# A change to a kernel

A Trainium2 kernel in raw Bass. Each change is traced through the code before it is run; then its result is given, and at the end why.

## The inputs

From the reference program:

~~~python
kernel_name = 'mk_xattn_ffn_d1_seqx_r4_dc12c7'
~~~

The reference program's inputs, by name, type and shape:

~~~text
x: float32 [16, 256, 512]
ctx_2048: float32 [16, 256, 512]
L0_xattn_Wq: float32 [512, 2048]
L0_xattn_Wk: float32 [512, 2048]
L0_xattn_Wv: float32 [512, 2048]
L0_xattn_Wo: float32 [2048, 512]
L0_ffn_w_gate: float32 [2048, 512]
L0_ffn_w_up: float32 [2048, 512]
L0_ffn_w_down: float32 [512, 2048]
~~~

## The kernel

This version passes the check below. Parts that the changes do not touch are left out, as marked.

~~~python
import numpy as np
import concourse.bass as bass
from concourse import mybir
from contextlib import ExitStack
F32 = mybir.dt.float32
F16 = mybir.dt.float16
BF16 = mybir.dt.bfloat16
FP8 = mybir.dt.float8e4
I32 = mybir.dt.int32
ALU = mybir.AluOpType
ACT = mybir.ActivationFunctionType
AX_X = mybir.AxisListType.X
P = 128
B, S, D, H, HD, I = 16, 256, 512, 16, 128, 2048
BLOCK = 32
NBLK = D // BLOCK
KC = D // P
QUAD = 4
NQ = B * H // QUAD
QPB = H // QUAD
ROWS = S // QPB
TILES = B * S // P
CHUNKS = I // 512
FFN_TILES = 48
FFN_FROM, FFN_TO = QPB, QPB + FFN_TILES
PAIRS = 2 * TILES
WCHUNK = 8192
PIECE = 1024
PIECES = WCHUNK // PIECE
SLOTS = 4
EARLY = PIECES - QUAD
QK_AT, V_AT, O_AT = (0, 3, 4, 7), (1, 5), (2, 6)
X_SCALE, W_SCALE, V_SCALE, P_SCALE, C_SCALE = 8.0, 128.0, 8.0, 4096.0, 16.0
QK_OUT = HD ** -0.25 / (X_SCALE * W_SCALE)
V_OUT = V_SCALE / (X_SCALE * W_SCALE)
C_OUT = C_SCALE / (P_SCALE * V_SCALE)
O_OUT = 1.0 / (C_SCALE * W_SCALE)
EXP_MASK = 0x7F800000
TINY = 2.0 ** -100
PARTS = ((0, 0), (0, 1), (1, 0))
def build(nc, xq, kvt, wattn, wffn, xtok, out):
    xqs = nc.dram_tensor("x_scratch", (TILES, P, D), BF16, kind="Internal").ap()
    wqs = nc.dram_tensor("ffn_scratch", (FFN_TILES, P, 4 * P), BF16, kind="Internal").ap()
    ctx = ExitStack()
    with ctx:
        def sb(name, cols, dt, rows=P):
            return ctx.enter_context(nc.sbuf_tensor(name, [rows, cols], dt))
        def bank(name):
            return ctx.enter_context(nc.psum_tensor(name, [P, 512], F32))
        def sem(name):
            return ctx.enter_context(nc.semaphore(name))
        wall = sb("attn_weights", QPB * 2 * WCHUNK, F16)
        xT = sb("xT", 2 * 2 * KC * 2 * P, F16)
        kvT = sb("kvT", 2 * 2 * KC * 2 * P, F16)
        qk = sb("qk", 2 * 512, F16)
        prob = sb("prob", 512, F32)
        psplit = sb("psplit", 2 * 2 * 2 * 256, F16)
        probT = sb("probT", 2 * 512, F16)
        vbuf = sb("vbuf", 2 * 2 * 2 * 256, F16)
        cbuf = sb("cbuf", QUAD * 2 * 256, F16)
        acc = sb("acc", 2 * 2 * D, F32)
# ... lines 62 to 71 left out
        rsum = sb("rsum", 2, F32)
        rrec = sb("rrec", 2, F32)
        wsrc = sb("ffn_w", 512, F32)
        wy = sb("ffn_y", 512, F32)
# ... lines 76 to 98 left out
        def carve(cols, dt=F32):
            at = places[0]
            places[0] += cols * mybir.dt.size(dt) // 4
            assert places[0] <= WCHUNK
            t = space[:, at:places[0]]
            return t if dt == F32 else t.bitcast(dt)
        sil = carve(2 * 512)
        inter = carve(4 * 512)
# ... lines 107 to 113 left out
        FW = 2 * 2 * WCHUNK
        fw = wall[:, FW:FW + FFN_TILES * 512].bitcast(BF16)
        bS, bQK, bC, bV, bPT, bO, bX, bW = [bank(n) for n in
                                            ("b_s", "b_qk", "b_c", "b_v", "b_pt", "b_o", "b_x", "b_w")]
        pW = bPT[:, 0:256].bitcast(BF16)
        o_bank = [bO, bW]
        gate = [bPT, bQK]
        up = [bX, bV]
        first_bank = [bX, bW]
        names = """waited ident_ready zeroed first_x_loaded first_kv_loaded
            first_stats first_aggr first_step first_rstd first_xn first_tr first_hi first_kv_hi first_lo
            stage_loaded0 stage_loaded1 stage_loaded2 stage_loaded3 piece_hi piece_lo_even piece_lo_odd
            x_loaded kv_loaded stats_done aggr_done rstd_step rstd_done xn_ready x_tr x_hi x_lo kv_hi kv_lo
            s_done max_done exp_done sum_scaled rec_done
            qk_done qk_hi qk_lo c_done c_hi c_lo v_done v_hi v_lo p_hi p_lo pt_loaded o_done o_added
            acc_loaded x1_stored
            ffn_loaded ffn_amax ffn_pow ffn_scale ffn_inv ffn_y ffn_exp ffn_magic ffn_add ffn_sub ffn_clip ffn_q
            ffn_tr ffn_moved ffn_stored gate_up_resident down_resident
            t_stats t_aggr t_step t_rstd t_xn x_amax_done x_pow_done x_scale_done x_inv_done x_round x_clip x_q
            xq_stored xqT_loaded0 xqT_loaded1
            gu_done silu_done inner_done i_amax_done i_pow_done i_inv_done i_scale_done i_round_a i_round_b i_clip i_q
            iqT_loaded0 iqT_loaded1 iqT_loaded2 iqT_loaded3 down_done d_moved out_stored0 out_stored1"""
        sm = {n: sem(n) for n in names.split()}
        sm["first_loaded"] = [sem(f"first_loaded{pc}") for pc in range(PIECES)]
        block = ctx.enter_context(nc.Block())
        def wait_apart(eng, name, value):
            eng.wait_ge(sm[name], value)
            eng.sem_inc(sm["waited"], 1)
        def par_tile(buf, n):
            return buf[:, bass.ds((n & 4) * 512, 2048)].rearrange("p (t c h f) -> p t c h f", t=2, c=KC, h=2)
        def prep_slot(buf, m, part):
            v = buf[:, :].rearrange("p (u c h z f) -> p u z h c f", u=4, c=KC, h=2, z=2)
            return v[:, bass.ds((m >> 1) & 3, 1), bass.ds(m & 1, 1), part, :, :].rearrange("p u z c f -> p (u z c) f")
        def attn_w(n, part, off, size):
            return wall[:, bass.ds((n & 3) * (2 * WCHUNK) + part * WCHUNK + off, size)]
        def piece(chunk, pc, part):
            return wall[:, bass.ds(chunk * (2 * WCHUNK) + part * WCHUNK + pc * PIECE, PIECE)]
        def wait_split(eng, chunk, pc):
            eng.wait_ge(sm["piece_lo_odd" if pc % 2 else "piece_lo_even"], chunk * (PIECES // 2) + pc // 2 + 1)
        def staged(chunk, pc):
            if isinstance(chunk, int) and chunk == 0:
                return first_stage[:, pc * PIECE:(pc + 1) * PIECE]
            return stages[pc % SLOTS]
        def first_slot(buf, tile_, part):
            return buf[:, tile_ * 1024:(tile_ + 1) * 1024].rearrange("p (c h f) -> p h c f", c=KC, h=2)[:, part]
        def first_kv(m):
            return first_kv_rows[:, m * KC * ROWS:(m + 1) * KC * ROWS].rearrange("p (c f) -> p c f", c=KC)
        def half(buf, part, size=512):
            return buf[:, part * size:(part + 1) * size]
        def by_block(t):
            return t.rearrange("p (b e) -> p b e", e=BLOCK)
        def spread(t):
            return t[:, :, None].to_broadcast([P, t.shape[1], BLOCK])
        def p_part(k, q, part):
            at = (k % 2) * 1024 + q * 512 + part * 256
            return psplit[:, at:at + 256]
        @block.sync
        def _(eng):
            def load_piece(g, slot):
                eng.dma_start(stages[slot],
                              wattn[bass.ds(g, 1), :, :].rearrange("g p f -> p (g f)")
                              ).then_inc(sm[f"stage_loaded{slot}"], 16)
# ... lines 176 to 183 left out
            def transpose_p(i, half_):
                wait_apart(eng, "p_lo", i + 1)
                wait_apart(eng, "c_done", i + 1)
                eng.dma_start_transpose(probT[:, :].rearrange("p (j f) -> p j f", j=8),
                                        half(psplit, half_, 1024)).then_inc(sm["pt_loaded"], 16)
            def reload(g):
                eng.wait_ge(sm["piece_lo_odd" if g % 2 else "piece_lo_even"], g // 2 + 1)
                load_piece(g + SLOTS, g % SLOTS)
            def load_ffn(w):
                eng.dma_start(wsrc[:, :], wffn[bass.ds(w, 1), :, :].rearrange("g p f -> p (g f)")
                              ).then_inc(sm["ffn_loaded"], 16)
            def store_ffn(w):
                eng.wait_ge(sm["ffn_moved"], w + 1)
                eng.dma_start(wqs[bass.ds(w, 1), :, :].rearrange("g p f -> p (g f)"), wt[:, :]
                              ).then_inc(sm["ffn_stored"], 16)
            def ffn_quad(n, store=True, load=True):
                for k in range(QUAD):
                    transpose_p(4 * n + k, k % 2)
                    if store and k == 0:
                        store_ffn(n - FFN_FROM - 1)
                    if load and k == 1:
                        w = n - FFN_FROM
                        eng.wait_ge(sm["ffn_y"], w + 1)
                        load_ffn(w + 1)
# ... lines 208 to 223 left out
            def load_x_tile(t, at):
                if not isinstance(t, int) or t >= 2:
                    wait_apart(eng, "gu_done", 4 * (t - 1))
                wait_apart(eng, "xq_stored", 16 * (t + 1))
                eng.dma_start_transpose(half(xqT, at).rearrange("p (c f) -> p c f", c=KC),
                                        xqs[bass.ds(t, 1), :, :].rearrange("g p f -> p (g f)")
                                        ).then_inc(sm[f"xqT_loaded{at}"], 16)
            def transpose_inner(v, at):
                wait_apart(eng, "i_q", v + 1)
                if not isinstance(v, int) or v >= 4:
                    wait_apart(eng, "down_done", v - 3)
                eng.dma_start_transpose(half(iqT, at, 1024).rearrange("p (j f) -> p j f", j=8),
                                        half(iq, at % 2, 1024)).then_inc(sm[f"iqT_loaded{at}"], 16)
            def tile(t, at, more=True):
                if more:
                    load_x_tile(t + 1, 1 - at)
                for h in range(2):
                    transpose_inner(2 * t + h, 2 * at + h)
# ... lines 242 to 251 left out
        def _(eng):
# ... lines 253 to 262 left out
            def load_x(r):
                eng.dma_start(xrow[:, :], xq[bass.ds((r + QPB) & (NQ - 1), 1), :, :].rearrange("g p f -> p (g f)")
                              ).then_inc(sm["x_loaded"], 16)
            def load_kv(r):
                eng.dma_start(kvrow[:, :], kvt[bass.ds((r + QPB) & (NQ - 1), 1), :, :].rearrange("g p f -> p (g f)")
                              ).then_inc(sm["kv_loaded"], 16)
            def rstd(rows, width, aggr, step, done, m):
                def then(ins, k):
                    ins.then_inc(sm[step], 1)
                    wait_apart(eng, step, 5 * m + k)
# ... lines 273 to 282 left out
            def split_piece(chunk, pc):
                wait_apart(eng, "piece_hi", chunk * PIECES + pc + 1)
                eng.tensor_tensor(piece(chunk, pc, 1), staged(chunk, pc), piece(chunk, pc, 0), ALU.subtract
                                  ).then_inc(sm["piece_lo_odd"], 1)
            def prep(r):
                rstd(ROWS, 1, "aggr_done", "rstd_step", "rstd_done", r)
                wait_apart(eng, "xn_ready", r + 1)
                load_x(r + 1)
                split = 0 if not isinstance(r, int) or r >= QPB else QUAD // 2 if r == QPB - 1 else QUAD
                for k in range(QUAD):
                    if k == 2:
                        wait_apart(eng, "kv_lo", r + 1)
                        load_kv(r + 1)
                    if k < split:
                        g = EARLY + 2 * k + 1
                        split_piece(r + g // PIECES, g % PIECES)
            def round_ffn(w):
                eng.wait_ge(sm["ffn_magic"], w + 1)
                eng.tensor_tensor(wr, wy[:, :], wc, ALU.add).then_inc(sm["ffn_add"], 1)
                eng.wait_ge(sm["ffn_add"], w + 1)
                eng.tensor_tensor(wr, wr, wc, ALU.subtract).then_inc(sm["ffn_sub"], 1)
                wait_apart(eng, "ffn_sub", w + 1)
                eng.tensor_scalar(wr, wr, 6.0, -6.0, ALU.min, ALU.max).then_inc(sm["ffn_clip"], 1)
                eng.wait_ge(sm["ffn_clip"], w + 1)
                eng.wait_ge(sm["ffn_tr"], w)
                eng.tensor_tensor(by_block(wb[:, :]), by_block(wr), spread(ws), ALU.mult).then_inc(sm["ffn_q"], 1)
            def tile_rstd(b):
                def then(ins, k):
                    ins.then_inc(sm["t_step"], 1)
                    wait_apart(eng, "t_step", 5 * b + k)
# ... lines 313 to 321 left out
            def x_round(t, j):
                wait_apart(eng, "x_inv_done", t + 1)
                if not isinstance(t, int) or t > 0:
                    wait_apart(eng, "x_clip", t)
                eng.tensor_tensor(by_block(x8), by_block(half(xn, j)), spread(x_inv), ALU.mult, saturate=False
                                  ).then_inc(sm["x_round"], 1)
            def x_rescale(t):
                wait_apart(eng, "x_clip", t + 1)
                wait_apart(eng, "x_scale_done", t + 1)
                eng.tensor_tensor(by_block(xq_b), by_block(xq_b), spread(x_scale), ALU.mult).then_inc(sm["x_q"], 1)
                wait_apart(eng, "x_q", t + 1)
                eng.dma_start(xqs[bass.ds(t, 1), :, :].rearrange("g p f -> p (g f)"), xq_b
                              ).then_inc(sm["xq_stored"], 16)
            def store_x1(b, slot):
                wait_apart(eng, "o_added", 2 * (b + 1))
                eng.dma_start(out[bass.ds(2 * b, 2), :, :].rearrange("t p d -> p t d"), slot
                              ).then_inc(sm["x1_stored"], 16)
            def batch(s, ffn=False, more=True, prepare=True):
                slot = acc[:, bass.ds((s & 1) * 2 * D, 2 * D)].rearrange("p (t d) -> p t d", t=2)
                first_s = isinstance(s, int) and s == 0
# ... lines 342 to 375 left out
            with eng.Fori(13, 15) as s:
                batch(s)
            batch(B - 1, more=False, prepare=False)
            x_rescale(2 * B - 3)
            store_x1(B - 1, acc[:, 0:2 * D].rearrange("p (t d) -> p t d", t=2))
            def round_b(v, h):
                wait_apart(eng, "i_inv_done", v + 1)
                if not isinstance(v, int) or v >= 2:
                    wait_apart(eng, "i_clip", v - 1)
                eng.tensor_tensor(by_block(half(i8, 2 * h + 1)), by_block(half(inter, 2 * h + 1)),
                                  spread(i_inv[:, NBLK:2 * NBLK]), ALU.mult, saturate=False
                                  ).then_inc(sm["i_round_b"], 1)
            def rescale(v, h):
                wait_apart(eng, "i_clip", v + 1)
                wait_apart(eng, "i_scale_done", v + 1)
                q = half(iq, h, 1024)
                eng.tensor_tensor(by_block(q), by_block(q), spread(i_scale), ALU.mult).then_inc(sm["i_q"], 1)
            def add_out(t, at):
                wait_apart(eng, "d_moved", t + 1)
                eng.dma_start(out[bass.ds(t, 1), :, :].rearrange("g p f -> p (g f)"), half(dsum, at),
                              accum_op=ALU.add).then_inc(sm[f"out_stored{at}"], 16)
# ... lines 397 to 427 left out
        def _(eng):
            def hi(dst, src, scale, ready, value, done):
                eng.wait_ge(sm[ready], value)
                eng.activation(dst, src, ACT.Copy, scale=scale).then_inc(sm[done], 1)
            def split_piece(chunk, pc):
                if isinstance(chunk, int) and chunk == 0:
                    eng.wait_ge(sm["first_loaded"][pc], 16)
                else:
                    eng.wait_ge(sm[f"stage_loaded{pc % SLOTS}"],
                                16 * ((chunk - 1) * (PIECES // SLOTS) + pc // SLOTS + 1))
                last = eng.activation(piece(chunk, pc, 0), staged(chunk, pc), ACT.Copy, scale=W_SCALE)
                if pc % 2:
                    last = eng.activation(staged(chunk, pc), staged(chunk, pc), ACT.Copy, scale=W_SCALE)
                last.then_inc(sm["piece_hi"], 1)
            def x_prep(m):
                hi(prep_slot(xT, m + QPB, 0), bX[:, 0:KC * ROWS].rearrange("p (c f) -> p c f", c=KC), X_SCALE,
                   "x_tr", m + 1, "x_hi")
            def kv_prep(m):
                hi(prep_slot(kvT, m + QPB, 0), kvrow[:, :].rearrange("p (c f) -> p c f", c=KC), X_SCALE,
                   "kv_loaded", 16 * (m + 1), "kv_hi")
            def quad(n, front=True, split=0, ffn=False, prepare=True):
                for k in range(QUAD):
                    i = 4 * n + k
                    if front or k == 0:
                        eng.wait_ge(sm["max_done"], i + 1)
                        eng.wait_ge(sm["p_lo"], i)
                        for q in range(2):
                            last = eng.activation(half(prob, q, 256), half(bS, q, 256), ACT.Exp,
                                                  bias=nmax[:, q:q + 1], scale=1.0, accum_out=rsum[:, q:q + 1])
                        last.then_inc(sm["exp_done"], 1)
                        if not isinstance(n, int) or i >= 2:
                            eng.wait_ge(sm["pt_loaded"], 16 * (i - 1))
                        eng.wait_ge(sm["rec_done"], i + 1)
                        for q in range(2):
                            last = eng.activation(p_part(k, q, 0), half(prob, q, 256), ACT.Copy, scale=rrec[:, q:q + 1])
                        last.then_inc(sm["p_hi"], 1)
                    if front:
                        hi(half(qk, 0), bQK[:, :], QK_OUT, "qk_done", i + 1, "qk_hi")
                    if front or k < 2:
                        hi(half(cbuf, 2 * ((k + 2) % 4), 256), bC[:, 0:256], C_OUT, "c_done", i + 1, "c_hi")
                    if front:
                        hi(half(vbuf, 2 * k, 256), bV[:, 0:256], V_OUT, "v_done", i + 1, "v_hi")
                    if prepare and k == 1:
                        kv_prep(n)
                    if prepare and k == 2:
                        x_prep(n)
                    if ffn and k == 0:
                        w = n - FFN_FROM - 1
                        eng.wait_ge(sm["ffn_tr"], w + 1)
                        if not isinstance(w, int) or w > 0:
                            eng.wait_ge(sm["ffn_stored"], 16 * w)
                        eng.activation(wt[:, :], pW, ACT.Copy).then_inc(sm["ffn_moved"], 1)
                    if isinstance(n, int) and n == NQ and k == 0:
                        eng.preload_act_table(ACT.Silu)
                        silu(0, 0)
                        silu(0, 1)
                    if k < split:
                        for g in (EARLY + 2 * k, EARLY + 2 * k + 1):
                            split_piece(n + g // PIECES, g % PIECES)
            def load_resident(w0, w1, quads, done):
                eng.wait_ge(sm["v_done"], 4 * quads)
                eng.wait_ge(sm["o_done"], 4 * quads)
                eng.dma_start(fw[:, w0 * 512:w1 * 512].rearrange("p (w f) -> p w f", w=w1 - w0),
                              wqs[w0:w1].rearrange("w p f -> p w f")).then_inc(sm[done], 16)
            def silu(t, k):
                u = 4 * t + k
                eng.wait_ge(sm["gu_done"], u + 1)
                if not isinstance(t, int) or u >= 2:
                    eng.wait_ge(sm["inner_done"], u - 1)
                eng.activation(half(sil, k % 2), gate[k % 2][:, :], ACT.Silu).then_inc(sm["silu_done"], 1)
            eng.preload_act_table(ACT.Exp)
            split_piece(0, 0)
            for m in range(QPB):
                hi(prep_slot(kvT, m, 0), first_kv(m), X_SCALE, "first_kv_loaded", 16, "first_kv_hi")
            split_piece(0, 1)
            for tile_ in range(2):
                hi(first_slot(xT, tile_, 0), first_bank[tile_][:, :].rearrange("p (c f) -> p c f", c=KC), X_SCALE,
                   "first_tr", tile_ + 1, "first_hi")
            for pc in range(2, EARLY):
# ... lines 507 to 511 left out
            quad(FFN_FROM)
            quad(FFN_FROM + 1, ffn=True)
            with eng.Fori(FFN_FROM + 2, FFN_TO + 1) as n:
                quad(n, ffn=True)
            with eng.Fori(FFN_TO + 1, NQ - 4) as n:
                quad(n)
            for n in range(NQ - 4, NQ - 1):
                quad(n, prepare=False)
            eng.wait_ge(sm["ffn_stored"], 16 * FFN_TILES)
            load_resident(0, 32, NQ - 1, "gate_up_resident")
            quad(NQ - 1, prepare=False)
            load_resident(32, FFN_TILES, NQ, "down_resident")
            quad(NQ, front=False, prepare=False)
            def move_down(t, at):
                eng.wait_ge(sm["down_done"], 2 * t + 2)
                if not isinstance(t, int) or t >= 2:
                    eng.wait_ge(sm[f"out_stored{at}"], 8 * (t - at))
                eng.activation(half(dsum, at), o_bank[at][:, :], ACT.Copy).then_inc(sm["d_moved"], 1)
            def scale(v):
                eng.wait_ge(sm["i_pow_done"], v + 1)
                if not isinstance(v, int) or v > 0:
                    eng.wait_ge(sm["i_q"], v)
                eng.activation(i_scale, i_pow, ACT.Copy, scale=16.0).then_inc(sm["i_scale_done"], 1)
            def tile(t, at, begun=0, out_=True):
                for h in range(2):
                    for k in (2 * h, 2 * h + 1):
                        if k >= begun:
                            silu(t, k)
                    if out_ and h == 0:
                        move_down(t - 2, at)
                    scale(2 * t + h)
            tile(0, 0, begun=2, out_=False)
            tile(1, 1, out_=False)
# ... lines 545 to 552 left out
        def _(eng):
            eng.wait_ge(sm["ident_ready"], 6)
            def lo(dst, src, hi_part, scale, ready, value, done):
                eng.wait_ge(sm[ready], value)
                eng.scalar_tensor_tensor(out=dst, in0=src, scalar=scale, in1=hi_part,
                                         op0=ALU.mult, op1=ALU.subtract).then_inc(sm[done], 1)
            def split_piece(chunk, pc):
                g = chunk * PIECES + pc
                lo(piece(chunk, pc, 1), staged(chunk, pc), piece(chunk, pc, 0),
                   W_SCALE, "piece_hi", g + 1, "piece_lo_even")
            def x_stats(m):
                eng.wait_ge(sm["x_loaded"], 16 * (m + 1))
                eng.bn_stats(stat[0:ROWS, 0:6], xrow[:, :]).then_inc(sm["stats_done"], 1)
                wait_apart(eng, "stats_done", m + 1)
                eng.bn_aggr(mv[0:ROWS, 0:2], stat[0:ROWS, 0:6]).then_inc(sm["aggr_done"], 1)
            def apply(dst, src, rows, tile_=0):
                return eng.tensor_scalar(dst, src, mv[0:rows, 2 * tile_:2 * tile_ + 1], rs[0:rows, tile_:tile_ + 1],
                                         ALU.subtract, ALU.mult)
            def x_apply(m):
                eng.wait_ge(sm["x_tr"], m)
                eng.wait_ge(sm["rstd_done"], m + 1)
                apply(xnorm[:, :], xrow[:, :], ROWS).then_inc(sm["xn_ready"], 1)
            def x_lo(m):
                lo(prep_slot(xT, m + QPB, 1), bX[:, 0:KC * ROWS].rearrange("p (c f) -> p c f", c=KC),
                   prep_slot(xT, m + QPB, 0), X_SCALE, "x_hi", m + 1, "x_lo")
            def kv_lo(m):
                lo(prep_slot(kvT, m + QPB, 1), kvrow[:, :].rearrange("p (c f) -> p c f", c=KC),
                   prep_slot(kvT, m + QPB, 0), X_SCALE, "kv_hi", m + 1, "kv_lo")
            def ffn_scales(w):
                eng.wait_ge(sm["ffn_loaded"], 16 * (w + 1))
                eng.tensor_reduce(wa[:, :], by_block(wsrc[:, :]), AX_X, ALU.max, apply_absolute_value=True
                                  ).then_inc(sm["ffn_amax"], 1)
                scales(wa[:, :], wp[:, :], ws[:, :], wi[:, :], w, 0.25, "ffn_amax", "ffn_pow", "ffn_scale", "ffn_inv",
                       ffn_free=w)
            def scales(a, p, s, inv, m, factor, amax, pw, scale, inverse, ffn_free=None):
                eng.wait_ge(sm[amax], m + 1)
                eng.tensor_scalar(p.bitcast(I32), a.bitcast(I32), EXP_MASK, None, ALU.bitwise_and
                                  ).then_inc(sm[pw], 1)
                eng.wait_ge(sm[pw], m + 1)
                if ffn_free is not None:
                    eng.wait_ge(sm["ffn_q"], ffn_free)
                eng.tensor_scalar(s, p, TINY, factor, ALU.max, ALU.mult).then_inc(sm[scale], 1)
                eng.wait_ge(sm[scale], m + 1)
                eng.tensor_scalar(inv.bitcast(I32), s.bitcast(I32), -1.0, float(254 << 23), ALU.mult, ALU.add
                                  ).then_inc(sm[inverse], 1)
                wait_apart(eng, inverse, m + 1)
            def ffn_y(w):
                eng.wait_ge(sm["ffn_q"], w)
                eng.tensor_tensor(by_block(wy[:, :]), by_block(wsrc[:, :]), spread(wi), ALU.mult).then_inc(sm["ffn_y"], 1)
                eng.wait_ge(sm["ffn_y"], w + 1)
                eng.tensor_scalar(wc.bitcast(I32), wy[:, :].bitcast(I32), EXP_MASK, None, ALU.bitwise_and
                                  ).then_inc(sm["ffn_exp"], 1)
                eng.wait_ge(sm["ffn_exp"], w + 1)
                eng.tensor_scalar(wc, wc, 1.0, 1.5 * 2.0 ** 22, ALU.max, ALU.mult
                                  ).then_inc(sm["ffn_magic"], 1)
            def inner(t, k):
                v = 2 * t + k // 2
                eng.wait_ge(sm["silu_done"], 4 * t + k + 1)
                if not isinstance(t, int) or v >= 2:
                    eng.wait_ge(sm["i_round_b"], v - 1)
                eng.tensor_tensor(half(inter, k), up[k % 2][:, :], half(sil, k % 2), ALU.mult
                                  ).then_inc(sm["inner_done"], 1)
            def x1_stats(b, j):
                wait_apart(eng, "o_added", 2 * (b + 1))
                eng.bn_stats(tstat[:, 6 * j:6 * j + 6], acc[:, bass.ds(((b + 1) & 1) * (2 * D) + j * D, D)]
                             ).then_inc(sm["t_stats"], 1)
            def x1_aggr(b):
                wait_apart(eng, "t_stats", 2 * (b + 1))
                for j in range(2):
                    last = eng.bn_aggr(tmv[:, 2 * j:2 * j + 2], tstat[:, 6 * j:6 * j + 6])
                last.then_inc(sm["t_aggr"], 1)
            def x1_apply(b, j):
                t = 2 * b + j
                eng.wait_ge(sm["t_rstd"], b + 1)
                if not isinstance(b, int) or b > 0:
                    wait_apart(eng, "x_round", t - 1)
                eng.tensor_scalar(half(xn, j), acc[:, bass.ds(((b + 1) & 1) * (2 * D) + j * D, D)],
                                  tmv[:, 2 * j:2 * j + 1], trs[:, j:j + 1], ALU.subtract, ALU.mult
                                  ).then_inc(sm["t_xn"], 1)
            def x_reduce(t, j):
                eng.wait_ge(sm["t_xn"], t + 1)
                eng.tensor_reduce(x_amax, by_block(half(xn, j)), AX_X, ALU.max, apply_absolute_value=True
                                  ).then_inc(sm["x_amax_done"], 1)
            def x_scales(t):
                if not isinstance(t, int) or t > 0:
                    wait_apart(eng, "x_q", t)
                powers_of(x_amax, x_pow, "x_amax_done", t, "x_pow_done")
                inverse_of(x_pow, x_inv, "x_pow_done", t, "x_inv_done")
                eng.tensor_scalar(x_scale, x_pow, 16.0, None, ALU.mult).then_inc(sm["x_scale_done"], 1)
            def x_clip(t):
                eng.wait_ge(sm["x_round"], t + 1)
                if not isinstance(t, int) or t > 0:
                    wait_apart(eng, "xq_stored", 16 * t)
                eng.tensor_scalar(xq_b, x8, 7.5 / 64, -7.5 / 64, ALU.min, ALU.max).then_inc(sm["x_clip"], 1)
            def powers_of(amax, pw, ready, m, done):
                eng.wait_ge(sm[ready], m + 1)
                eng.tensor_scalar(pw.bitcast(I32), amax.bitcast(I32), EXP_MASK, None, ALU.bitwise_and
                                  ).then_inc(sm[done], 1)
            def inverse_of(pw, inv, ready, m, done):
                eng.wait_ge(sm[ready], m + 1)
                eng.tensor_scalar(inv.bitcast(I32), pw.bitcast(I32), -1.0, float(250 << 23), ALU.mult, ALU.add
                                  ).then_inc(sm[done], 1)
# ... lines 655 to 669 left out
                    x_scales(2 * b + 1)
                if q == 4 and k == 3:
                    x_clip(2 * b + 1)
            def quad(n, front=True, split=0, ffn=False, prepare=True, s=0, q=0):
                w = n - FFN_FROM
                ends = q == QPB
                for k in range(QUAD):
                    i = 4 * n + k
                    if front or k == 0:
                        eng.wait_ge(sm["s_done"], i + 1)
                        eng.tensor_reduce(nmax[:, :], bS[:, :].rearrange("p (q f) -> p q f", q=2), AX_X, ALU.max,
                                          negate=True).then_inc(sm["max_done"], 1)
                    if front or k == 0:
                        eng.wait_ge(sm["exp_done"], i + 1)
                        eng.tensor_scalar(rsum[:, :], rsum[:, :], 1.0 / P_SCALE, None, ALU.mult
                                          ).then_inc(sm["sum_scaled"], 1)
                        eng.wait_ge(sm["sum_scaled"], i + 1)
                        eng.reciprocal(rrec[:, :], rsum[:, :]).then_inc(sm["rec_done"], 1)
                        eng.wait_ge(sm["p_hi"], i + 1)
                        for z in range(2):
                            last = eng.scalar_tensor_tensor(
                                out=p_part(k, z, 1), in0=half(prob, z, 256), scalar=rrec[:, z:z + 1],
                                in1=p_part(k, z, 0), op0=ALU.mult, op1=ALU.subtract)
                        last.then_inc(sm["p_lo"], 1)
                    if front:
                        lo(half(qk, 1), bQK[:, :], half(qk, 0), QK_OUT, "qk_hi", i + 1, "qk_lo")
                    if front or k < 2:
                        at = 2 * ((k + 2) % 4)
                        lo(half(cbuf, at + 1, 256), bC[:, 0:256], half(cbuf, at, 256), C_OUT, "c_hi", i + 1, "c_lo")
                    if front:
                        lo(half(vbuf, 2 * k + 1, 256), bV[:, 0:256], half(vbuf, 2 * k, 256), V_OUT,
                           "v_hi", i + 1, "v_lo")
                    if prepare and k == 0:
                        x_stats(n)
                    if ffn and k == 0:
                        ffn_scales(w)
                    if prepare and k == 1:
                        x_apply(n)
                        kv_lo(n)
                    if ffn and k == 1:
                        ffn_y(w)
                    if prepare and k == 2:
                        x_lo(n)
                    if isinstance(n, int) and n == NQ and k == 0:
                        inner(0, 0)
                        inner(0, 1)
                    if ends and k >= 2:
                        eng.wait_ge(sm["o_done"], i + 1)
                        if k == 2:
                            eng.wait_ge(sm["acc_loaded"], 16 * (s + 1))
                        a = acc[:, bass.ds(((s + 1) & 1) * (2 * D) + (k % 2) * D, D)]
                        eng.scalar_tensor_tensor(out=a, in0=o_bank[k % 2][:, :], scalar=O_OUT, in1=a, op0=ALU.mult,
                                                 op1=ALU.add).then_inc(sm["o_added"], 1)
                    if q and (not isinstance(s, int) or s > 0):
                        x1_step(s - 1, q, k)
                    if k < split:
                        g = EARLY + 2 * k
                        split_piece(n + g // PIECES, g % PIECES)
# ... lines 728 to 738 left out
            for m in range(QPB):
                lo(prep_slot(kvT, m, 1), first_kv(m), prep_slot(kvT, m, 0), X_SCALE,
                   "first_kv_hi", m + 1, "first_lo")
            for tile_ in range(2):
                lo(first_slot(xT, tile_, 1), first_bank[tile_][:, :].rearrange("p (c f) -> p c f", c=KC),
                   first_slot(xT, tile_, 0), X_SCALE, "first_hi", tile_ + 1, "first_lo")
            for pc in range(2, EARLY, 2):
# ... lines 746 to 749 left out
            quad(QPB - 1, split=QUAD // 2)
            quad(FFN_FROM, ffn=True, s=0, q=QPB)
            for q in range(1, QPB + 1):
                quad(QPB + q, ffn=True, s=1, q=q)
            with eng.Fori(2, FFN_TILES // QPB) as s:
                for q in range(1, QPB + 1):
                    quad(QPB * s + q, ffn=True, s=s, q=q)
            for n in range(FFN_TILES + 1, NQ + 1):
                s = (n - 1) // QPB
                quad(n, front=(n < NQ), ffn=(n < FFN_TO), prepare=(n < NQ - 4), s=s, q=n - QPB * s)
            def reduce(v, h):
                eng.wait_ge(sm["inner_done"], 2 * v + 2)
                eng.tensor_reduce(i_amax, by_block(half(inter, h, 1024)), AX_X, ALU.max, apply_absolute_value=True
                                  ).then_inc(sm["i_amax_done"], 1)
            def scales(v):
                if not isinstance(v, int) or v > 0:
                    wait_apart(eng, "i_scale_done", v)
                powers_of(i_amax, i_pow, "i_amax_done", v, "i_pow_done")
                inverse_of(i_pow, i_inv, "i_pow_done", v, "i_inv_done")
            def round_a(v, h):
                wait_apart(eng, "i_inv_done", v + 1)
                eng.tensor_tensor(by_block(half(i8, 2 * h)), by_block(half(inter, 2 * h)), spread(i_inv[:, 0:NBLK]),
                                  ALU.mult, saturate=False).then_inc(sm["i_round_a"], 1)
            def clip(t, at, h):
                v = 2 * t + h
                eng.wait_ge(sm["i_round_a"], v + 1)
                wait_apart(eng, "i_round_b", v + 1)
                if not isinstance(t, int) or t >= 1:
                    wait_apart(eng, f"iqT_loaded{2 * (1 - at) + h}", 8 * (t - 1 - (1 - at)) + 16)
                eng.tensor_scalar(half(iq, h, 1024), half(i8, h, 1024), 7.5 / 64, -7.5 / 64, ALU.min, ALU.max
                                  ).then_inc(sm["i_clip"], 1)
            def tile(t, at, begun=0, last_batch=False):
# ... lines 782 to 815 left out
        def _(eng):
            eng.wait_ge(sm["ident_ready"], 6)
            eng.wait_ge(sm["zeroed"], 3)
            def product(out, pairs):
                for a, (l, r) in enumerate(pairs):
                    last = eng.matmul(out, l, r, start=(a == 0), stop=(a == len(pairs) - 1))
                return last
            def x_transpose(m):
                eng.wait_ge(sm["xn_ready"], m + 1)
                wait_apart(eng, "x_lo", m)
                for c in range(KC):
                    last = eng.transpose(bX[:, c * ROWS:(c + 1) * ROWS], xnorm[:, c * P:(c + 1) * P],
                                         ident[0:ROWS, 0:ROWS])
                last.then_inc(sm["x_tr"], 1)
            def ffn_rhs(tile0, c):
                return (fw[:, tile0 * 512:(tile0 + 4) * 512]
                        .rearrange("p (r c f) -> p r c f", r=4, c=4)[:, :, c, :])
            def gate_up(t, k, at):
                u = 4 * t + k
                if k == 0:
                    eng.wait_ge(sm[f"xqT_loaded{at}"], 8 * (t - at) + 16)
                if not isinstance(t, int) or u >= 2:
                    eng.wait_ge(sm["inner_done"], u - 1)
                for first, dst in ((0, gate), (16, up)):
                    last = product(dst[k % 2][:, :], [
                        (half(xqT, at)[:, c * P:(c + 1) * P], ffn_rhs(first + 4 * k, c)) for c in range(KC)])
                last.then_inc(sm["gu_done"], 1)
            def scores(i):
                eng.wait_ge(sm["qk_lo"], i)
                eng.wait_ge(sm["exp_done"], i)
                for q in range(2):
                    last = product(half(bS, q, 256), [
                        (qk[:, a * 512 + q * P:a * 512 + (q + 1) * P], qk[:, b * 512 + 256:b * 512 + 512])
                        for a, b in PARTS])
                last.then_inc(sm["s_done"], 1)
            def context(i, k):
                eng.wait_ge(sm["pt_loaded"], 16 * i)
                eng.wait_ge(sm["c_lo"], i)
                eng.wait_ge(sm["v_lo"], min(i, 4 * NQ) if isinstance(i, int) else i)
                pair, hh = (1 if k < 2 else 0), k % 2
                last = product(bC[:, 0:256].rearrange("p (q f) -> p q f", q=2), [
                    (vbuf[:, ((pair * 2 + kt) * 2 + a) * 256 + hh * P:((pair * 2 + kt) * 2 + a) * 256 + (hh + 1) * P],
                     probT[:, :].rearrange("p (q a t f) -> p q a t f", q=2, a=2, t=2)[:, :, b, kt, :])
                    for kt in range(2) for a, b in PARTS])
                last.then_inc(sm["c_done"], 1)
            def project(n, k, batch, place, fresh=False):
                if place == 1 and k < 2 and (not isinstance(batch, int) or batch > 0):
                    eng.wait_ge(sm["o_added"], 2 * batch - 1 + k)
                if fresh and k % 2 == 0:
                    wait_split(eng, n, O_AT[k // 2])
                pairs = [
                    (cbuf[:, (s * 2 + a) * 256 + (k % 2) * P:(s * 2 + a) * 256 + (k % 2 + 1) * P],
                     attn_w(n, b, O_AT[s // 2] * PIECE + (s % 2) * 512, 512))
                    for s in (2 * (k // 2), 2 * (k // 2) + 1) for a, b in PARTS]
                for at, (l, r) in enumerate(pairs):
                    last = eng.matmul(o_bank[k % 2][:, :], l, r, start=(place == 1 and k < 2 and at == 0),
                                      stop=(place == 0 and k >= 2 and at == len(pairs) - 1))
                last.then_inc(sm["o_done"], 1)
            def quad(n, fresh=False, ffn=False, prepare=True):
                q = n % QPB if isinstance(n, int) else None
                quad_at(n, (n + QPB - 1) // QPB - 1, q, fresh, ffn, prepare)
            def quad_at(n, batch, place, fresh=False, ffn=False, prepare=True):
                xb, kb = par_tile(xT, n), par_tile(kvT, n)
                for k in range(QUAD):
                    i = 4 * n + k
                    scores(i)
                    if fresh:
                        wait_split(eng, n, QK_AT[k])
                    for which, src in ((0, xb), (1, kb)):
                        last = product(half(bQK, which, 256).rearrange("p (t f) -> p t f", t=2), [
                            (attn_w(n, a, QK_AT[k] * PIECE + (which * KC + c) * P, P), src[:, :, c, b, :])
                            for c in range(KC) for a, b in PARTS])
                    last.then_inc(sm["qk_done"], 1)
                    context(i, k)
                    if fresh and k % 2 == 0:
                        wait_split(eng, n, V_AT[k // 2])
                    last = product(bV[:, 0:256], [
                        (kb[:, k % 2, c, a, :], attn_w(n, b, V_AT[k // 2] * PIECE + c * 256, 256))
                        for c in range(KC) for a, b in PARTS])
                    last.then_inc(sm["v_done"], 1)
                    if prepare and k == 2:
                        x_transpose(n)
                    if ffn and k == 0:
                        w = n - FFN_FROM - 1
                        eng.wait_ge(sm["ffn_q"], w + 1)
                        if not isinstance(w, int) or w > 0:
                            eng.wait_ge(sm["ffn_moved"], w)
                        for c in range(4):
                            last = eng.transpose(pW[:, c * P:(c + 1) * P], wb[:, c * P:(c + 1) * P], identb[:, :])
                        last.then_inc(sm["ffn_tr"], 1)
                    if isinstance(n, int) and n == 0:
                        eng.sem_inc(sm["o_done"], 1)
                    else:
                        project(n, k, batch, place, fresh)
            for tile_ in range(2):
                eng.wait_ge(sm["first_xn"], tile_ + 1)
                for c in range(KC):
                    last = eng.transpose(first_bank[tile_][:, c * P:(c + 1) * P],
                                         first_norm[:, tile_ * D + c * P:tile_ * D + (c + 1) * P], ident[:, :])
                last.then_inc(sm["first_tr"], 1)
            def ready(n):
                eng.wait_ge(sm["x_lo"], n)
                eng.wait_ge(sm["kv_lo"], n)
            eng.wait_ge(sm["first_lo"], QPB + 2)
            quad(0, fresh=True)
            for n in range(1, QPB):
                ready(n)
                quad(n, fresh=True)
            ready(FFN_FROM)
            quad(FFN_FROM)
            for q in range(1, QPB + 1):
                ready(FFN_FROM + q)
                quad(FFN_FROM + q, ffn=True)
            with eng.Fori(2, FFN_TO // QPB) as s:
                for q in range(1, QPB + 1):
                    ready(QPB * s + q)
                    quad_at(QPB * s + q, s, q % QPB, ffn=True)
            for n in range(FFN_TO + 1, NQ):
                if n < NQ - 4:
                    ready(n)
                quad(n, prepare=(n < NQ - 4))
            def down(t, at, h):
                eng.wait_ge(sm[f"iqT_loaded{2 * at + h}"], 8 * (t - at) + 16)
                if h == 0 and (not isinstance(t, int) or t >= 2):
                    eng.wait_ge(sm["d_moved"], t - 1)
                for k in range(2):
                    for c in range(4):
                        from_ = (at * 2 + h) * 1024 + k * 512 + c * P
                        last = eng.matmul(o_bank[at][:, :], iqT[:, from_:from_ + P], ffn_rhs(32 + 4 * (2 * h + k), c),
                                          start=(h == 0 and k == 0 and c == 0), stop=(h == 1 and k == 1 and c == 3))
                last.then_inc(sm["down_done"], 1)
            i = 4 * NQ
            scores(i)
            context(i, 0)
            project(NQ, 0, B - 1, 0)
            project(NQ, 1, B - 1, 0)
            eng.wait_ge(sm["gate_up_resident"], 16)
            eng.wait_ge(sm["ffn_moved"], FFN_TILES)
            eng.wait_ge(sm["x_lo"], NQ - 4)
            gate_up(0, 0, 0)
            gate_up(0, 1, 0)
            context(i + 1, 1)
            eng.wait_ge(sm["c_lo"], i + 2)
            project(NQ, 2, B - 1, 0)
            project(NQ, 3, B - 1, 0)
            def tile(t, at, begun=0):
                for h in range(2):
                    for k in (2 * h, 2 * h + 1):
                        if k >= begun:
                            gate_up(t, k, at)
                    if not isinstance(t, int) or t - 2 + h >= 0:
                        down(t - 2 + h, (at + h) % 2, 1 - h)
            tile(0, 0, begun=2)
            eng.wait_ge(sm["down_resident"], 16)
            eng.wait_ge(sm["o_added"], 2 * B)
            tile(1, 1)
            tile(2, 0)
# ... lines 973 to 979 left out
def kernel(x, ctx_2048, L0_xattn_Wq, L0_xattn_Wk, L0_xattn_Wv, L0_xattn_Wo,
# ... lines 981 to 983 left out
    x, kv = np.asarray(x), np.asarray(ctx_2048)
    xq = x.reshape(NQ, ROWS, D)
    kvt = kv.reshape(NQ, ROWS, KC, P).transpose(0, 3, 2, 1).reshape(NQ, P, KC * ROWS)
    wq = np.asarray(L0_xattn_Wq)
    wk = np.asarray(L0_xattn_Wk)
# ... lines 989 to 1002 left out
    for name, a in arrays.items():
        arrays[name] = a = np.ascontiguousarray(a)
        args.append(nc.dram_tensor(name, a.shape, mybir.dt.from_np(a.dtype), kind="ExternalInput").ap())
    out = nc.dram_tensor("out", (TILES, P, D), F32, kind="ExternalOutput").ap()
# ... lines 1007 to 1010 left out
~~~

## The check

Each version is built for the chip and then run in the instruction-level simulator with its race detector on. The run must end, and the outputs must be finite and agree with the reference within bounds. A version can fail by a data race, a semaphore race, a deadlock, NaN or inf, wrong values, a read of memory that it has not written, or a refusal by the build. The simulator fills memory that was never written with NaN and refuses most reads of bytes that still belong to an earlier tile.

## Change 1, to the kernel above

~~~diff
--- before.py
+++ after.py
@@ -125,7 +125,7 @@
             stage_loaded0 stage_loaded1 stage_loaded2 stage_loaded3 piece_hi piece_lo_even piece_lo_odd
             x_loaded kv_loaded stats_done aggr_done rstd_step rstd_done xn_ready x_tr x_hi x_lo kv_hi kv_lo
             s_done max_done exp_done sum_scaled rec_done
-            qk_done qk_hi qk_lo c_done c_hi c_lo v_done v_hi v_lo p_hi p_lo pt_loaded o_done o_added
+            qk_hi qk_lo c_done c_hi c_lo v_done v_hi v_lo p_hi p_lo pt_loaded o_done o_added
             acc_loaded x1_stored
             ffn_loaded ffn_amax ffn_pow ffn_scale ffn_inv ffn_y ffn_exp ffn_magic ffn_add ffn_sub ffn_clip ffn_q
             ffn_tr ffn_moved ffn_stored gate_up_resident down_resident
@@ -448,6 +448,8 @@
             def quad(n, front=True, split=0, ffn=False, prepare=True):
                 for k in range(QUAD):
                     i = 4 * n + k
+                    if front:
+                        hi(half(qk, 0), bQK[:, :], QK_OUT, "s_done", i + 1, "qk_hi")
                     if front or k == 0:
                         eng.wait_ge(sm["max_done"], i + 1)
                         eng.wait_ge(sm["p_lo"], i)
@@ -455,19 +457,18 @@
                             last = eng.activation(half(prob, q, 256), half(bS, q, 256), ACT.Exp,
                                                   bias=nmax[:, q:q + 1], scale=1.0, accum_out=rsum[:, q:q + 1])
                         last.then_inc(sm["exp_done"], 1)
+                    if front:
+                        hi(half(vbuf, 2 * k, 256), bV[:, 0:256], V_OUT, "v_done", i + 1, "v_hi")
+                    if front or k == 0:
                         if not isinstance(n, int) or i >= 2:
                             eng.wait_ge(sm["pt_loaded"], 16 * (i - 1))
                         eng.wait_ge(sm["rec_done"], i + 1)
                         for q in range(2):
-                            last = eng.activation(p_part(k, q, 0), half(prob, q, 256), ACT.Copy, scale=rrec[:, q:q + 1])
-                        last.then_inc(sm["p_hi"], 1)
-                    if front:
-                        hi(half(qk, 0), bQK[:, :], QK_OUT, "qk_done", i + 1, "qk_hi")
+                            eng.activation(p_part(k, q, 0), half(prob, q, 256), ACT.Copy, scale=rrec[:, q:q + 1]
+                                           ).then_inc(sm["p_hi"], 1)
                     if front or k < 2:
                         hi(half(cbuf, 2 * ((k + 2) % 4), 256), bC[:, 0:256], C_OUT, "c_done", i + 1, "c_hi")
-                    if front:
-                        hi(half(vbuf, 2 * k, 256), bV[:, 0:256], V_OUT, "v_done", i + 1, "v_hi")
-                    if prepare and k == 1:
+                    if prepare and k == 0:
                         kv_prep(n)
                     if prepare and k == 2:
                         x_prep(n)
@@ -599,6 +600,7 @@
             def ffn_y(w):
                 eng.wait_ge(sm["ffn_q"], w)
                 eng.tensor_tensor(by_block(wy[:, :]), by_block(wsrc[:, :]), spread(wi), ALU.mult).then_inc(sm["ffn_y"], 1)
+            def ffn_magic(w):
                 eng.wait_ge(sm["ffn_y"], w + 1)
                 eng.tensor_scalar(wc.bitcast(I32), wy[:, :].bitcast(I32), EXP_MASK, None, ALU.bitwise_and
                                   ).then_inc(sm["ffn_exp"], 1)
@@ -679,37 +681,41 @@
                         eng.wait_ge(sm["s_done"], i + 1)
                         eng.tensor_reduce(nmax[:, :], bS[:, :].rearrange("p (q f) -> p q f", q=2), AX_X, ALU.max,
                                           negate=True).then_inc(sm["max_done"], 1)
+                    if front:
+                        lo(half(qk, 1), bQK[:, :], half(qk, 0), QK_OUT, "qk_hi", i + 1, "qk_lo")
+                    if prepare and k == 0:
+                        x_stats(n)
+                    if prepare and k == 1:
+                        kv_lo(n)
+                    if ffn and k == 2:
+                        ffn_magic(w)
+                    if prepare and k == 3:
+                        x_lo(n)
                     if front or k == 0:
                         eng.wait_ge(sm["exp_done"], i + 1)
                         eng.tensor_scalar(rsum[:, :], rsum[:, :], 1.0 / P_SCALE, None, ALU.mult
                                           ).then_inc(sm["sum_scaled"], 1)
                         eng.wait_ge(sm["sum_scaled"], i + 1)
                         eng.reciprocal(rrec[:, :], rsum[:, :]).then_inc(sm["rec_done"], 1)
-                        eng.wait_ge(sm["p_hi"], i + 1)
+                    if front:
+                        lo(half(vbuf, 2 * k + 1, 256), bV[:, 0:256], half(vbuf, 2 * k, 256), V_OUT,
+                           "v_hi", i + 1, "v_lo")
+                    if front or k == 0:
                         for z in range(2):
+                            eng.wait_ge(sm["p_hi"], 2 * i + z + 1)
                             last = eng.scalar_tensor_tensor(
                                 out=p_part(k, z, 1), in0=half(prob, z, 256), scalar=rrec[:, z:z + 1],
                                 in1=p_part(k, z, 0), op0=ALU.mult, op1=ALU.subtract)
                         last.then_inc(sm["p_lo"], 1)
-                    if front:
-                        lo(half(qk, 1), bQK[:, :], half(qk, 0), QK_OUT, "qk_hi", i + 1, "qk_lo")
                     if front or k < 2:
                         at = 2 * ((k + 2) % 4)
                         lo(half(cbuf, at + 1, 256), bC[:, 0:256], half(cbuf, at, 256), C_OUT, "c_hi", i + 1, "c_lo")
-                    if front:
-                        lo(half(vbuf, 2 * k + 1, 256), bV[:, 0:256], half(vbuf, 2 * k, 256), V_OUT,
-                           "v_hi", i + 1, "v_lo")
-                    if prepare and k == 0:
-                        x_stats(n)
                     if ffn and k == 0:
                         ffn_scales(w)
                     if prepare and k == 1:
                         x_apply(n)
-                        kv_lo(n)
                     if ffn and k == 1:
                         ffn_y(w)
-                    if prepare and k == 2:
-                        x_lo(n)
                     if isinstance(n, int) and n == NQ and k == 0:
                         inner(0, 0)
                         inner(0, 1)
@@ -841,7 +847,6 @@
                         (half(xqT, at)[:, c * P:(c + 1) * P], ffn_rhs(first + 4 * k, c)) for c in range(KC)])
                 last.then_inc(sm["gu_done"], 1)
             def scores(i):
-                eng.wait_ge(sm["qk_lo"], i)
                 eng.wait_ge(sm["exp_done"], i)
                 for q in range(2):
                     last = product(half(bS, q, 256), [
@@ -851,7 +856,6 @@
             def context(i, k):
                 eng.wait_ge(sm["pt_loaded"], 16 * i)
                 eng.wait_ge(sm["c_lo"], i)
-                eng.wait_ge(sm["v_lo"], min(i, 4 * NQ) if isinstance(i, int) else i)
                 pair, hh = (1 if k < 2 else 0), k % 2
                 last = product(bC[:, 0:256].rearrange("p (q f) -> p q f", q=2), [
                     (vbuf[:, ((pair * 2 + kt) * 2 + a) * 256 + hh * P:((pair * 2 + kt) * 2 + a) * 256 + (hh + 1) * P],
@@ -878,15 +882,15 @@
                 xb, kb = par_tile(xT, n), par_tile(kvT, n)
                 for k in range(QUAD):
                     i = 4 * n + k
-                    scores(i)
                     if fresh:
                         wait_split(eng, n, QK_AT[k])
+                    eng.wait_ge(sm["qk_lo"], i)
                     for which, src in ((0, xb), (1, kb)):
-                        last = product(half(bQK, which, 256).rearrange("p (t f) -> p t f", t=2), [
+                        product(half(bQK, which, 256).rearrange("p (t f) -> p t f", t=2), [
                             (attn_w(n, a, QK_AT[k] * PIECE + (which * KC + c) * P, P), src[:, :, c, b, :])
                             for c in range(KC) for a, b in PARTS])
-                    last.then_inc(sm["qk_done"], 1)
-                    context(i, k)
+                    scores(i)
+                    eng.wait_ge(sm["v_lo"], i)
                     if fresh and k % 2 == 0:
                         wait_split(eng, n, V_AT[k // 2])
                     last = product(bV[:, 0:256], [
@@ -906,7 +910,9 @@
                     if isinstance(n, int) and n == 0:
                         eng.sem_inc(sm["o_done"], 1)
                     else:
+                        eng.wait_ge(sm["c_lo"], i)
                         project(n, k, batch, place, fresh)
+                    context(i, k)
             for tile_ in range(2):
                 eng.wait_ge(sm["first_xn"], tile_ + 1)
                 for c in range(KC):
@@ -931,7 +937,7 @@
                     ready(QPB * s + q)
                     quad_at(QPB * s + q, s, q % QPB, ffn=True)
             for n in range(FFN_TO + 1, NQ):
-                if n < NQ - 4:
+                if n <= NQ - 4:
                     ready(n)
                 quad(n, prepare=(n < NQ - 4))
             def down(t, at, h):
@@ -945,10 +951,13 @@
                                           start=(h == 0 and k == 0 and c == 0), stop=(h == 1 and k == 1 and c == 3))
                 last.then_inc(sm["down_done"], 1)
             i = 4 * NQ
+            eng.wait_ge(sm["qk_lo"], i)
             scores(i)
-            context(i, 0)
+            eng.wait_ge(sm["c_lo"], i)
             project(NQ, 0, B - 1, 0)
             project(NQ, 1, B - 1, 0)
+            eng.wait_ge(sm["v_lo"], i)
+            context(i, 0)
             eng.wait_ge(sm["gate_up_resident"], 16)
             eng.wait_ge(sm["ffn_moved"], FFN_TILES)
             eng.wait_ge(sm["x_lo"], NQ - 4)
~~~

### Trace

1. The diff, in order.
- Names: `qk_done` is dropped.
- ACT `quad`: the `qk_hi` cast moves first, on `s_done`. `v_hi` moves between Exp and the `p_hi` copies. `p_hi` is incremented twice per step. `kv_prep` moves from k=2's predecessor k=1 to k=0.
- DVE: `ffn_y` is split, and its second half becomes `ffn_magic`.
- DVE `quad`: `qk_lo` follows the max. `x_stats` (k=0), `kv_lo` (k=1), `ffn_magic` (k=2) and `x_lo` (k=3) come before the `exp_done` wait. `v_lo` comes before `p_lo`. The `p_hi` wait is `2 * i + z + 1`.
- PE: `scores` loses its `qk_lo` wait and `context` its `v_lo` wait. The step becomes QK, scores, V, extras, project, context. `ready` also covers n=60. The tail is reordered.

2. bQK and `qk`. PE at step i does `wait_ge(sm["qk_lo"], i)`, writes bQK, then runs scores(i), which reads `qk` of step i-1. At i=0, the wait is 0 and `qk` comes from the start-up covered by `zeroed`. At i=1, `qk_lo` 1 means both casts of step 0 are done. Can ACT cast bQK before PE finishes it? It waits for `s_done` i+1, attached to the last scores matmul. The Trainium skill's TensorE page says matmuls complete in program order, so the QK products are complete. The same wait proves that scores(i) has read the old `qk` before it is overwritten. At i=255, the tail's `qk_lo` 256 covers the last cast and also protects `gate[1]` = bQK. Closed.

3. bS, `nmax`, `prob`, `rsum`. scores(i+1) waits `exp_done` i+1, and Exp followed `max_done` i+1, so both readers of bS are finished. Exp(i+1) waits `p_lo` i+1, so the last DVE read of `prob` and `rsum` precedes the overwrite. `nmax` for i+1 is written after `s_done` i+2, itself after `exp_done` i+1. Closed.

4. `p_hi` counts. ACT adds two per step. Step 0: 1 and 2, and the DVE waits 1 and 2. Step 100: waits 201 and 202. Step 256 (NQ, k=0): 513 and 514; ACT has made 2*257=514. While DVE handles half 0, ACT writes half 1: different bytes. `rrec` is rewritten by DVE only after `exp_done` i+2, which waited `p_lo` i+1, which waited both `p_hi` increments. DVE's own read of `rrec` is ordered through `rec_done` → ACT → `p_hi`. The psplit half k%2 was last read by transpose i-2, covered by `pt_loaded` 16*(i-1). Of `p_hi` and `p_lo`, Sync waits only on `p_lo`, still one per step.

5. `vbuf` and bV. V(i) waits `v_lo` i, so bV is drained. context(i) at k=0,1 reads slots 2,3 and at k=2,3 reads slots 0,1. At k=2 it needs V of i-2 and i-1; the preceding `v_lo` i covers them. Does moving context after V let v_hi(i) overwrite a slot still being read? v_hi(i) writes slot k once V(i) is done. Slot 0 was read by contexts i-2 and i-1, both before V(i) on PE. Slot 2 at k=2: readers k=0,1, also before. Slots 1 and 3 have the same distances. During context(i), v_hi(i) may write slot k, but context(i) reads the other pair. Closed.

6. `cbuf`, bC, `probT`. context writes cbuf slot (k+2)%4; project at k=0,1 reads slots 0,1 and at k=2,3 slots 2,3. Those come from contexts i-2, i-1 at the even k, and `wait_ge(sm["c_lo"], i)` before project proves both parts. c_hi(0) writes slot 2, whose readers were projects k=2,3 of the prior quad. context(i) retains `pt_loaded` 16*i and `c_lo` i, so the operand probT is still P(i-1), and the next transpose waits `c_done` i+1.

7. Kv and x preparation. kv_prep(4) targets m=8: u=(8>>1)&3=0, the half last read by quads 0–3. ACT at quad 4, k=0 has passed `s_done` 17 and `v_done` 17, both after all quad-3 products. `kv_loaded` 16*(n+1) comes from prep(n-1), which needs only `kv_lo` n and split pieces of quad n-1. kv_lo at DVE k=1 waits `kv_hi`, issued by ACT at the end of k=0. x_lo at k=3 waits `x_hi`, issued at k=2 after `x_tr`. bX is rewritten only after `x_lo` m.

8. Does PE still see x in time? x_lo(59) is now after qk_lo of k=2, and the removed indirect cover matters for n=60. `if n <= NQ - 4: ready(n)` calls ready(60), waiting x_lo 60, and exactly 60 preparations (0..59) occur. Other first uses have `ready` too. x_stats(n) needs `x_loaded`, sent after xn_ready n in prep(n-1), not after anything of quad n.

9. Weight pieces. context(i) now waits behind V and project. Can a piece needed there depend on context(i)? Step k=2 needs pieces 4,5,6, whose ACT halves are cast at the ends of k=0 and k=1. k=0 needs 0,1,2, cast at k=2,3 of the previous quad. Piece 5's odd part needs xn_ready, given by DVE at k=1. PE k=2 is later, so no cycle arises. Sync's reload order is partly left out. ACT cannot reach step 2's p_hi without those casts in either version, so transpose(4n+2) gains no new dependence on a later reload.

10. FFN quantisation. sync reloads `wsrc` after `ffn_y`; `ffn_magic` reads only `wy` and `wc`. ffn_y(w+1) waits `ffn_q` w+1, so `wy` survives round_ffn(w); `wc` is protected by the earlier wait in ffn_y(w). PE transposes w at k=0 of the next quad on `ffn_q`, after magic at k=2. Could DVE at k=1 wait in x1_step for Pool work queued behind round_ffn of the same quad? x1_step and Pool's batch are partly left out, so this cannot be settled. The visible x_clip(2b+1) at k=3 comes after magic.

11. Tail. i=256: qk_lo 256, scores, c_lo 256, project 0 and 1, v_lo 256, context 0. bQK, bV and bX (`x_lo` 60) are free before gate_up. context(257) waits `pt_loaded` 16*257 and `c_lo` 257. Resident loads wait `v_done` and `o_done` 252, then 256, both after the QK reads of quads 62 and 63. project(255) precedes context(255), so no wait starves.

12. Weighing. The riskiest new access is ACT's early cast of bQK with no own increment; `s_done` i+1 on an in-order PE closes it. The overwrite of vbuf with context moved late is closed by context(i-1) preceding V(i). The one residual concern is a possible cycle in the left-out Pool order around `ffn_magic`. The forecast is a pass.

Verdict before the run: it passes the check (chance of passing: 84 in 100).

### Result

The version passed the check. It also gave the right result on a Trainium2 chip.

## Why change 1 passed

A near version failed with a data race:

~~~text
RaceCondition: Single-core race (core 0)
READ(xT) without proper synchronization with prior op WRITE(xT) which is DVE instruction #2826, but this READ is only synchronized with DVE instructions through #2825.
Prior Instruction I-5653 : DVE TensorScalarPtr wait:S[x_hi]>=60 out=[dt.float16@xT_set+3264:[[4096, 128], [256, 4], [1, 64]]] in=[dt.float32@b_x_set:[[512, 128], [1, 256]], 8, dt.float16@xT_set+3136:[[4096, 128], [256, 4], [1, 64]]] op0=AluOpType.mult reverse0=False op1=AluOpType.subtract reverse1=False apply_transpose=False is_tensor_scalar_addr=False is_scalar_tensor_tensor=True is_tensor_tensor_scan=False negate_second_output=False  update:S[x_lo]++1
[cut]
~~~

From that version to this one:

~~~diff
--- before.py
+++ after.py
@@ -938,5 +938,5 @@
                     quad_at(QPB * s + q, s, q % QPB, ffn=True)
             for n in range(FFN_TO + 1, NQ):
-                if n < NQ - 4:
+                if n <= NQ - 4:
                     ready(n)
                 quad(n, prepare=(n < NQ - 4))
~~~

The most fragile place is PE's first read of `xT` in quad 60. Before the change, `x_lo(59)` was issued at k=2, ahead of the `qk_lo` of k=3. PE's `wait_ge(sm["qk_lo"], i)` with i = 240 therefore covered it.

Now `if prepare and k == 3: x_lo(n)` stands directly after that step's `qk_lo`. The wait for 240 stops one DVE instruction short, and the QK products follow it at once; the `v_lo` wait comes only after them.

`if n <= NQ - 4: ready(n)` closes the gap. NQ is 64, so `ready(60)` waits `x_lo` 60, which the last preparation (n = 59) supplies.

The near version kept `n < NQ - 4`, so quad 60 had no such wait. Its message fits. The prior write waits `S[x_hi]>=60` and updates `x_lo`, which is `x_lo(59)`. It is DVE #2826, while the read is synchronized only through #2825, likely the `qk_lo` just before it. The message does not print the reader; the QK matmul of quad 60 is likely. The deciding rule, that a semaphore wait covers DVE work only up to the instruction that incremented it, comes from the message.

The trace in hindsight. The forecast was right. Step 8 decided it, naming both the lost indirect cover and the line that restores it.

Step 8 places the move wrongly: "x_lo(59) is now after qk_lo of k=2". It was already after that one; it now follows the `qk_lo` of k=3, which brings the count to 240.

Step 5 says "Slots 1 and 3 have the same distances". For slots 0 and 2 the readers are contexts i-2 and i-1; for slots 1 and 3 they are i-3 and i-2. The closure stands.

Step 7 says that `prep(n-1)` "needs only kv_lo n and split pieces of quad n-1". The `kv_loaded` load there also stands behind the `rstd` steps and `wait_apart(eng, "xn_ready", r + 1)`, as step 8 itself says for `load_x`. Those come from `x_stats` and `x_apply` of quad n-1, so the conclusion stands.

Step 12 ranks the bQK cast riskiest, though the near version broke at `xT`.

Step 10, and the reload order in step 9, rested on left-out lines. The pass settles both doubts for the simulator, and the correct chip run agrees.

To carry over. When a producer is moved past the increment that a consumer waits on, check every consumer that relied on that increment for cover, above all in the last loop trips, where the direct wait is conditional.
